# A change to a kernel

A Trainium2 kernel in raw Bass. Each change is traced through the code before it is run; then its result is given, and at the end why.

## The inputs

From the reference program:

~~~python
kernel_name = 'mk_decoder_preln_d1_seqx_r8_d22f24'
~~~

The reference program's inputs, by name, type and shape:

~~~text
x: float32 [16, 128, 256]
ctx_1024: float32 [16, 128, 128]
fside_BxSx2_0: float32 [16, 128, 2]
L0_attn_q_w: float32 [256, 256]
L0_attn_q_b: float32 [256]
L0_attn_k_w: float32 [16, 256]
L0_attn_k_b: float32 [16]
L0_attn_v_w: float32 [16, 256]
L0_attn_v_b: float32 [16]
L0_attn_o_w: float32 [256, 256]
L0_attn_o_b: float32 [256]
L0_xattn_Wq: float32 [256, 256]
L0_xattn_Wkv: float32 [128, 512]
L0_xattn_Wout: float32 [256, 256]
L0_xattn_bout: float32 [256]
L0_ffn_router_w: float32 [16, 256]
L0_ffn_w_gate: float32 [16, 256, 176]
L0_ffn_w_up: float32 [16, 256, 176]
L0_ffn_w_down: float32 [16, 176, 256]
L0_ffn_sh_gate: float32 [256, 704]
L0_ffn_sh_up: float32 [256, 704]
L0_ffn_sh_down: float32 [704, 256]
L0_ffn_sh_gate_w: float32 [256, 1]
~~~

## The kernel

This version passes the check below. Parts that the changes do not touch are left out, as marked.

~~~python
from contextlib import ExitStack
import concourse.bass as bass
from concourse import mybir
F32 = mybir.dt.float32
F32R = mybir.dt.float32r
BF16 = mybir.dt.bfloat16
I32 = mybir.dt.int32
U32 = mybir.dt.uint32
ALU = mybir.AluOpType
ACT = mybir.ActivationFunctionType
AX = mybir.AxisListType
P = 128
NB = 16
D = 256
KC = D // P
# ... lines 16 to 24 left out
NE, TOPK, FE = 16, 4, 176
NSH = 4
TOK = NB * P
TT = 512
NT = TOK // TT
FS = NSH * FE
NCH = -(-FS // P)
UNITS = NCH * NT
ET = 2
EARLY = ET * NCH
FD = FE // 2
NBLK = TOPK * TOK // P + NE - 1
WXW = 4 * FE + 2 * D
# ... lines 38 to 44 stand in the diff
ROUND = 1.5 * 2 ** 23
PI_IN = 3.1415925
def need(eng, sem, value):
    if isinstance(value, int) and value <= 0:
        return
    eng.wait_ge(sem, value)
def by_strip(row):
    return row.rearrange("p (k i y d) -> p y k i d", k=2, i=4, y=2)
def prepare(nc, io, g, tmp):
    early = ExitStack()
    def sb(name, shape, dt=F32):
        return tmp.enter_context(nc.sbuf_tensor(name, shape, dt))
    def sem(name):
        g["spent"].append(early.enter_context(nc.semaphore(name)))
        return g["spent"][-1]
# ... lines 60 to 72 left out
    x, s1, mid, acc = g["x"], g["s1"], g["mid"], g["acc"]
    ident, nident, identb = g["ident"], g["nident"], g["identb"]
    q_in, o_in, kv_in, row_in, pos_in, ob_in, wb_in = (sem(n) for n in ("q_in", "o_in", "kv_in", "row_in", "pos_in", "ob_in", "wb_in"))
    cleared, built, consts = sem("cleared"), sem("built"), sem("consts")
    wT_done, wT_out, turned, trig_done = (sem(n) for n in ("wT_done", "wT_out", "turned", "trig_done"))
    permuted = sem("permuted")
    turned_row = sem("turned_row")
# ... lines 80 to 148 left out
        nc.vector.tensor_copy(g["wr"][:], small[:, 2, :, 0:NE + 1]).then_inc(wT_out, 1)
# ... lines 150 to 223 left out
def self_attention(nc, g, tmp):
    def sb(name, shape, dt=F32):
        return tmp.enter_context(nc.sbuf_tensor(name, shape, dt))
    def sem(name):
        return tmp.enter_context(nc.semaphore(name))
    x, s1, s2, mid, acc = g["x"], g["s1"], g["s2"], g["mid"], g["acc"]
# ... lines 230 to 234 left out
    stats = sb("a_stats", [P, 2, 6])
    mv = sb("a_mv", [P, 2, 2])
    rstd = sb("a_rstd", [P, 2, 2])
    xn = sb("a_xn", [P, 2, D])
# ... lines 239 to 241 left out
    pt = sb("a_pt", [P, 2, 2, 8, P])
    gate = sb("a_gate", [P, 2 * NB])
    sums = sb("a_sums", [P, 512])
# ... lines 245 to 247 left out
    stack_in = [sem(f"stack_in{i}") for i in range(SL)]
    mrow_in = [sem(f"mrow_in{i}") for i in range(2)]
    (init, ln_stats, ln_aggr, eps_done, rstd_done, xn_done, trx_done, xnT_done, proj_done, qkv_out, ob_added, s1_done, max_done,
     mT_done, mT_out, s2_done, exp_done, causal_done, pv_done, sums_out, tb_done, rc_done, o_normed, trO_done, oT_done, out_done,
     x_added, widened, tab_done, tab_out) = (sem("a_" + n) for n in (
        "init", "ln_stats", "ln_aggr", "eps_done", "rstd_done", "xn_done", "trx_done", "xnT_done", "proj_done", "qkv_out", "ob_added",
        "s1_done", "max_done", "mT_done", "mT_out", "s2_done", "exp_done", "causal_done", "pv_done", "sums_out", "tb_done", "rc_done",
# ... lines 255 to 261 stand in the diff
        return min(b, NB - 1) + 1
    def crossed(t):
# ... lines 264 to 266 left out
    def first_bank(i):
        return s2[:, 0, i, :] if i < 2 else s1[:, i - 2, :]
    def second_bank(i):
        return s2[:, i // 2, i % 2, :]
    def sync(sp, c):
        b = c + 1
        if there(b):
            sp.wait_ge(mT_out, b + 1)
# ... lines 275 to 280 left out
    def gpsimd(pool, c):
        for u in range(2):
            if there(c):
                pool.wait_ge(exp_done, 2 * c + u + 1)
# ... lines 285 to 288 left out
        if there(b):
            pool.wait_ge(ln_aggr, b + 1)
            nc.gpsimd.tensor_tensor(rstd[:, b % 2, 0:1], mv[:, b % 2, 1:2], g["ln_eps"][:, 0:1], ALU.add).then_inc(eps_done, 1)
            pool.wait_ge(eps_done, b + 1)
            nc.gpsimd.tensor_tensor(rstd[:, b % 2, 1:2], rstd[:, b % 2, 0:1], g["ln_pow"][:, 0:1], ALU.pow).then_inc(rstd_done, 1)
        b = c + 6
        if there(b):
            pool.wait_ge(xn_done, b + 1)
            if b == 0:
                pool.wait_ge(g["ready"]["wT_out"], 11)
            nc.gpsimd.tensor_tensor(x[:, b, :], x[:, b, :], g["ob"][:, 0, :], ALU.add).then_inc(ob_added, 1)
    def vector(dve, c):
        h = c + 2
        if there(h):
            need(dve, mT_done, h - 1)
            dve.wait_ge(s1_done, h + 1)
            nc.vector.tensor_reduce(mx[:, h % 2, 0:8], s2[:, 0].rearrange("p a (n k) -> p (a n) k", n=4), AX.X, ALU.max).then_inc(max_done, 1)
            nc.vector.tensor_reduce(mx[:, h % 2, 8:16], s1[:].rearrange("p a (n k) -> p (a n) k", n=4), AX.X, ALU.max).then_inc(max_done, 1)
# ... lines 307 to 335 left out
        for n in tables(c + 1):
# ... lines 337 to 339 left out
            for strip in range(4):
                src = trig[:, n // 4, 4 * (n % 4):4 * (n % 4) + 4, :].unsqueeze(3).broadcast_to([P, 4, 4, 8])
# ... lines 342 to 386 left out
    def tensor(pe, c):
# ... lines 388 to 443 left out
                last = nc.tensor.transpose(mid[:, P * q:P * q + P], wide[:, n % 2, q, :], g["ident"][:])
# ... lines 445 to 452 left out
                last = nc.tensor.transpose(s2[:, 1, 1, P * k:P * k + P], o[:, b % 2, P * k:P * k + P], g["ident"][:])
# ... lines 454 to 461 left out
                last = nc.tensor.transpose(s2[:, 1, 0, P * k:P * k + P], xn[:, b % 2, P * k:P * k + P], g["ident"][:])
            last.then_inc(trx_done, 1)
        b = c - 1
        if there(b):
            pe.wait_ge(sums_out, b + 1)
            for i in range(4):
                last = nc.tensor.transpose(acc[:, P * i:P * i + P], sums[:, P * i:P * i + P], g["ident"][:])
            last.then_inc(tb_done, 1)
# ... lines 470 to 492 left out
def cross_attention(nc, io, g, before, tmp):
    def sb(name, shape, dt=F32):
        return tmp.enter_context(nc.sbuf_tensor(name, shape, dt))
    def sem(name):
        return tmp.enter_context(nc.semaphore(name))
    x, s1, s2, mid, acc = g["x"], g["s1"], g["s2"], g["mid"], g["acc"]
    NH = 2 * NB
# ... lines 500 to 506 left out
    stats = sb("b_stats", [P, 2, 6])
    mv = sb("b_mv", [P, 2, 2])
    rstd = sb("b_rstd", [P, 2, 2])
    xn = sb("b_xn", [P, 2, D])
    ctx = sb("b_ctx", [P, 2, CTX])
# ... lines 512 to 519 stand in the diff
    qk_in = [sem(f"qk_in{i}") for i in range(SL)]
    mrow_in = [sem(f"b_mrow_in{i}") for i in range(2)]
    ctx_in = [sem(f"ctx_in{i}") for i in range(2)]
    (zeroed, init, ln_stats, ln_aggr, eps_done, rstd_done, xn_done, trx_done, xcT_done, proj_done, cos_done, sin_done, rot_done,
     ob_added, vp_done, v_out, s1_done, max_done, mT_done, mT_out, s2_done, exp_done, pv_done, sums_out, tb_done, rc_done,
     o_normed, trO_done, oT_done, out_done, x_added) = (sem("b_s_" + n) for n in (
# ... lines 526 to 532 stand in the diff
        return 0 <= h < NH
    def batch(n):
# ... lines 535 to 545 stand in the diff
            sp.dma_start(ctx[:, b % 2, :], io["ctx"][b]).then_inc(ctx_in[b % 2], 16)
        b = turned(c)
        if b is not None:
            sp.wait_ge(mT_out, b + 1)
            sp.dma_start(qk[HD_B:P:32, b % SL, :, 0, :], mT[:, b % 2, :]).then_inc(mrow_in[b % 2], 16)
        b = batch(c + 5)
        if b is not None:
# ... lines 553 to 557 left out
    def gpsimd(pool, c):
        b = batch(c + 8)
        if b is not None:
            pool.wait_ge(ln_aggr, b + 1)
            nc.gpsimd.tensor_tensor(rstd[:, b % 2, 0:1], mv[:, b % 2, 1:2], g["ln_eps"][:, 0:1], ALU.add).then_inc(eps_done, 1)
            pool.wait_ge(eps_done, b + 1)
            nc.gpsimd.tensor_tensor(rstd[:, b % 2, 1:2], rstd[:, b % 2, 0:1], g["ln_pow"][:, 0:1], ALU.pow).then_inc(rstd_done, 1)
        b = batch(c + 5)
        if b is not None:
# ... lines 567 to 570 left out
            nc.gpsimd.tensor_tensor(rot[:, b % 2, 0], by_cos[:, 0], by_sin[:, 1], ALU.subtract).then_inc(rot_done, 1)
            nc.gpsimd.tensor_tensor(rot[:, b % 2, 1], by_cos[:, 1], by_sin[:, 0], ALU.add).then_inc(rot_done, 1)
        b = batch(c + 7)
# ... lines 574 to 579 stand in the diff
            dve.wait_ge(out_done, b + 1)
            dve.wait_ge(ob_added, b + 1)
            nc.vector.tensor_tensor(x[:, b, :], mid[:, 0:D], x[:, b, :], ALU.add).then_inc(x_added, 1)
        b = batch(c + 8)
        if b is not None:
            dve.wait_ge(before["x_added"], b + 1)
            nc.vector.bn_stats(stats[:, b % 2, :], x[:, b, :]).then_inc(ln_stats, 1)
            dve.wait_ge(ln_stats, b + 1)
            need(dve, rstd_done, b - 1)
            nc.vector.bn_aggr(mv[:, b % 2, :], stats[:, b % 2, :]).then_inc(ln_aggr, 1)
        b = batch(c + 5)
        if b is not None:
            dve.wait_ge(proj_done, b + 1)
            need(dve, rot_done, 2 * b)
            for table, dst, done in ((1, by_cos, cos_done), (0, by_sin, sin_done)):
                nc.vector.tensor_tensor(dst[:].rearrange("p a w t -> p (a w) t"), mid[:].rearrange("p (a t) -> p a t", a=4),
                                        g["rope"][:, table, b, :].unsqueeze(1).broadcast_to([P, 4, P]), ALU.mult).then_inc(done, 1)
        b = batch(c + 7)
        if b is not None:
            dve.wait_ge(rstd_done, b + 1)
            need(dve, trx_done, b - 1)
            nc.vector.tensor_scalar(xn[:, b % 2, :], x[:, b, :], mv[:, b % 2, 0:1], rstd[:, b % 2, 1:2],
                                    ALU.subtract, ALU.mult).then_inc(xn_done, 1)
        h = c + 3
        if half(h):
# ... lines 605 to 607 left out
            nc.vector.tensor_reduce(rows[:, 0:2], s2[:, 0].rearrange("p a (n k) -> p a n k", n=4), AX.X, ALU.max).then_inc(max_done, 1)
            nc.vector.tensor_reduce(rows[:, 2:4], s1[:].rearrange("p a (n k) -> p a n k", n=4), AX.X, ALU.max).then_inc(max_done, 1)
        b = batch(c - 2)
        if b is not None:
            dve.wait_ge(tb_done, b + 1)
            need(dve, trO_done, b - 1)
            pv = acc[:].rearrange("p (i n) -> p i n", i=4)[:, :, 0:GW].rearrange("p i (h w) -> p i h w", w=HD_B + 1)
            rcv = rc[:].rearrange("p (i h) -> p i h", i=4)
            nc.vector.reciprocal(rcv, pv[:, :, :, HD_B]).then_inc(rc_done, 1)
# ... lines 617 to 627 stand in the diff
        b = turned(c)
        if b is not None:
# ... lines 630 to 632 left out
            nc.scalar.copy(mT[:, b % 2, :], s1[0:NH_B, 0, 0:P]).then_inc(mT_out, 1)
        exps(c, 1)
        b = batch(c - 2)
# ... lines 636 to 641 stand in the diff
            act.wait_ge(vp_done, b + 1)
            if b == 0:
                act.wait_ge(init, 6)
            need(act, pv_done, 2 * b - 2)
            for u in range(2):
                last = nc.scalar.copy(v[:, b % 2, :, u, :, UH * u:UH * u + HD_B],
                                      s2[:, 1, 0, 0:D].rearrange("p (i u n d) -> p u i n d", i=4, u=2, n=4)[:, u])
            last.then_inc(v_out, 1)
# ... lines 650 to 660 stand in the diff
                return
            if h == 0:
                pe.wait_ge(before["x_added"], NB)
            pe.wait_ge(mrow_in[(h // 2) % 2], 16 * (h // 4 + 1))
            pe.wait_ge(max_done, 2 * min(h + 2, NH - 1) + 1)
            need(pe, exp_done, 2 * h)
# ... lines 667 to 672 stand in the diff
                    pair = qk[rows, (h // 2) % SL, 4 * (h % 2) + n]
                    last = nc.tensor.matmul(second_bank(i)[:, P * n:P * n + P], pair[:, 1, :], pair[:, 0, :], start=(n == 0), stop=(n == 3))
            last.then_inc(s2_done, 1)
        def turn_max(b):
            if b is None:
                return
            pe.wait_ge(max_done, 4 * b + 4)
            nc.tensor.matmul(s1[:, 0, 0:P], mx[:, b % 2, :], g["nident"][:], start=True, stop=True).then_inc(mT_done, 1)
        def values(h):
# ... lines 682 to 684 left out
            if h == 0:
                pe.wait_ge(before["o_normed"], NB)
            pe.wait_ge(exp_done, 2 * h + 2)
# ... lines 688 to 694 left out
            last.then_inc(pv_done, 1)
        def scores(h, c):
# ... lines 697 to 701 left out
            if h == 0:
                pe.wait_ge(before["exp_done"], 2 * NB)
                pe.wait_ge(before["max_done"], 2 * NB)
                pe.wait_ge(before["mT_out"], NB)
            need(pe, max_done, 2 * h)
            need(pe, mT_out, h // 2)
            if half(c):
                pe.wait_ge(exp_done, 2 * c + 1)
# ... lines 710 to 713 left out
            last.then_inc(s1_done, 1)
        shifted(c)
# ... lines 716 to 721 stand in the diff
                pe.wait_ge(exp_done, 2 * c + 2)
            pe.wait_ge(xcT_done, min((c + 6) // 2, NB - 1) + 1)
            nc.tensor.matmul(s2[:, 1, 0, 0:D], xcT[:, b % 4, KC, :], g["wkv"][:, D:2 * D], start=True, stop=True).then_inc(vp_done, 1)
        b = batch(c - 2)
        if b is not None:
# ... lines 727 to 729 left out
            last.then_inc(tb_done, 1)
        b = batch(c + 6)
        if b is not None:
            pe.wait_ge(xcT_done, b + 1)
            need(pe, x_added, (c - 4) // 2 + 1)
            if b == 0:
                pe.wait_ge(before["qkv_out"], NB)
# ... lines 737 to 743 left out
        b = batch(c - 3)
        if b is not None:
            pe.wait_ge(o_normed, b + 1)
            if half(c):
                pe.wait_ge(exp_done, 2 * c + 2)
# ... lines 749 to 754 stand in the diff
            pe.wait_ge(ctx_in[b % 2], 16 * (b // 2 + 1))
            if half(c):
                pe.wait_ge(exp_done, 2 * c + 2)
            if c < 0:
                pe.wait_ge(before["exp_done"], 2 * min(c + BEHIND + 1, NB))
                pe.wait_ge(before["xnT_done"], NB)
            need(pe, v_out, min((c + 1) // 2, NB - 1) + 1)
            for k in range(KC):
                nc.tensor.transpose(s2[:, 1, 0, P * k:P * k + P], xn[:, b % 2, P * k:P * k + P], g["ident"][:])
            nc.tensor.transpose(s2[:, 1, 0, 2 * P:3 * P], ctx[:, b % 2, :], g["ident"][:]).then_inc(trx_done, 1)
# ... lines 765 to 778 left out
    first, last = a["steps"][0], b["steps"][1] + BEHIND
# ... lines 780 to 834 left out
def mixture(nc, io, g, out, tmp):
    def sb(name, shape, dt=F32):
# ... lines 837 to 849 stand in the diff
    stage = sb("stage", [P, 3584])
    sg = sb("silu_gate", [P, 2, TT])
# ... lines 852 to 869 stand in the diff
    top = sb("top", [P, NB, 8])
    red = sb("red", [P, 4, NB])
    comb = sb("comb", [P, NB, NE + 1])
    chosen = sb("chosen", [P, NB + 1, NE])
# ... lines 874 to 888 left out
    iota_i = sb("iota_i", [P, P], I32)
    iota_b = sb("iota_b", [P, P], BF16)
    lane_i = sb("lane_i", [P, 1], I32)
    lane = sb("lane", [P, 1])
# ... lines 893 to 898 left out
    slot_no_i = sb("slot_no_i", [P, NBLK], I32)
    slot_no = sb("slot_no", [P, NBLK])
# ... lines 901 to 913 stand in the diff
    hb = later[:, 4 * D:6 * D].rearrange("p (a n) -> p a n", a=2)
# ... lines 915 to 926 stand in the diff
    (gate_done, up_done, silu_done, up_out, h_done, h_hi, h_lo, down_done, acc_out) = (sem("u_" + n) for n in (
        "gate_done", "up_done", "silu_done", "up_out", "h_done", "h_hi", "h_lo", "down_done", "acc_out"))
    x_in = [sem(f"e_x_in{i}") for i in range(RING)]
    y_sent = [sem(f"e_y_sent{i}") for i in range(RING)]
    (xt_done, xt_out, gu_done, silu_e, h_e, ht_done, ht_out, y_done, y_out) = (sem("e_" + n) for n in (
        "xt_done", "xt_out", "gu_done", "silu", "h", "ht_done", "ht_out", "y_done", "y_out"))
    y_in = [sem(f"y_in{i}") for i in range(NB)]
    y_used, x_final = sem("y_used"), sem("x_final")
    def rows_of(u):
        return FS - P * (NCH - 1) if u % NCH == NCH - 1 else P
    with nc.Block() as block:
        @block.sync
        def _(sp):
# ... lines 940 to 942 left out
            sp.dma_start(raw_d[:, 0:NCH - 1, :], io["sh_down"][0:P * (NCH - 1), :].rearrange("(c p) n -> p c n", p=P)).then_inc(raw_in, 16)
            sp.dma_start(raw_d[0:FS - P * (NCH - 1), NCH - 1, :], io["sh_down"][P * (NCH - 1):FS, :]).then_inc(raw_in, 16)
            def experts(first, n):
                for w, name in enumerate(("w_gate", "w_up")):
                    for k in range(KC):
                        col = 2 * FE * k + FE * w
# ... lines 949 to 957 stand in the diff
            experts(12, 4)
            for i in range(RING):
                sp.wait_ge(y_sent[i], 16 * len(range(i, NBLK, RING)))
            for b in range(NB):
                sp.dma_start(yb[:, b].rearrange("p (j d) -> p j d", j=TOPK),
                             slot_rows[0:TOPK * TOK, :].rearrange("(j b p) d -> b p j d", j=TOPK, p=P)[b]).then_inc(y_in[b], 16)
# ... lines 964 to 966 left out
            for n in range(NB - 4, NB):
                if n < NB - 1:
                    sp.wait_ge(x_final, n + 1)
                else:
                    sp.wait_ge(acc_out, NT)
# ... lines 972 to 974 left out
        def _(pool):
            nc.gpsimd.iota(iota_i[:], [[1, P]], base=0, channel_multiplier=0).then_inc(consts, 1)
            nc.gpsimd.iota(lane_i[:], [[0, 1]], base=0, channel_multiplier=1).then_inc(consts, 1)
            nc.gpsimd.iota(slot_no_i[:], [[P, NBLK]], base=0, channel_multiplier=1).then_inc(consts, 1)
            nc.gpsimd.memset(ones_b[:], 1.0).then_inc(consts, 1)
            nc.gpsimd.memset(lower[:], 0.0).then_inc(consts, 1)
            nc.gpsimd.memset(resets[:], 1.0).then_inc(consts, 1)
            nc.gpsimd.memset(chosen[:, NB, :], 0.0).then_inc(consts, 1)
            pool.wait_ge(consts, 7)
# ... lines 984 to 995 stand in the diff
                nc.gpsimd.tensor_tensor(sgu[:, :, :, 1, P * q:P * q + n].rearrange("p w k n -> p (w k) n"),
                                        raw_gu[:, :, :, P * q:P * q + n].rearrange("p w k n -> p (w k) n"),
                                        sgu[:, :, :, 0, P * q:P * q + n].rearrange("p w k n -> p (w k) n").bitcast(F32), ALU.subtract)
                nc.gpsimd.tensor_tensor(sd[0:n, q, 1, :], raw_d[0:n, q, :], sd[0:n, q, 0, :].bitcast(F32), ALU.subtract).then_inc(w_lo, 1)
            def low_part(u):
# ... lines 1001 to 1003 left out
                nc.gpsimd.tensor_tensor(hlo[0:r, u % 2, :], h[0:r, u % 2, :], hhi[0:r, u % 2, :].bitcast(F32), ALU.subtract).then_inc(h_lo, 1)
# ... lines 1005 to 1008 left out
            def product(u):
# ... lines 1010 to 1012 left out
                nc.gpsimd.tensor_tensor(h[0:r, u % 2, :], h[0:r, u % 2, :], sg[0:r, u % 2, :], ALU.mult).then_inc(h_done, 1)
            for u in range(EARLY + 1):
                if u < EARLY:
# ... lines 1016 to 1023 stand in the diff
                        gather(n)
                if u >= 1:
# ... lines 1026 to 1043 left out
        def _(act):
            def split_hi(q):
                n = rows_of(q)
                if q == 0:
                    act.wait_ge(raw_in, 96)
# ... lines 1049 to 1069 stand in the diff
                need(act, h_done, u - 1)
                nc.scalar.activation(sg[0:r, u % 2, :], s1[0:r, u % 2, :], ACT.Silu).then_inc(silu_done, 1)
                act.wait_ge(up_done, u + 1)
                need(act, h_lo, u - 1)
                nc.scalar.copy(h[0:r, u % 2, :], s2[0:r, u % 2, 0, :]).then_inc(up_out, 1)
            def high_part(u):
                r = rows_of(u)
# ... lines 1077 to 1086 stand in the diff
                if u >= 1:
                    high_part(u - 1)
            act.wait_ge(gate_done, EARLY)
            for i in range(NBLK + 3):
                if i < NBLK:
                    act.wait_ge(xt_done, i + 1)
                    need(act, gu_done, i - 1)
                    nc.scalar.copy(xT[:, i % 2, :], s1[:, i % 2, 0:D]).then_inc(xt_out, 1)
                n = i - 1
                if 0 <= n < NBLK:
                    act.wait_ge(gu_done, n + 1)
                    need(act, h_e, n - 1)
                    nc.scalar.activation(sb_gate[:, n % 2, :], s2[:, n % 2, 0, 0:FE], ACT.Silu).then_inc(silu_e, 1)
                n = i - 3
                if 0 <= n:
# ... lines 1102 to 1104 left out
                    nc.scalar.copy(ys[:, n % RING, :], last2[:, n % 2, 0:D]).then_inc(y_out, 1)
# ... lines 1106 to 1108 left out
                if u > EARLY:
                    high_part(u - 1)
# ... lines 1111 to 1160 stand in the diff
            then(nc.vector.reciprocal(red[:, 1, :], red[:, 1, :]))
            then(nc.vector.tensor_tensor(pr[:, :, 0:NE], pr[:, :, 0:NE], wide(red[:, 1, :]), ALU.mult))
            for b in range(NB):
                last = nc.vector.max(out=top[:, b, :], in_=pr[:, b, 0:NE])
            then(last)
            then(nc.vector.memset(top[:, :, TOPK:8], -1.0))
            for b in range(NB):
                last = nc.vector.match_replace(out=rest[:, b, :], in_to_replace=top[:, b, :], in_values=pr[:, b, :], imm_value=-2.0)
            then(last)
            nc.vector.tensor_scalar(chosen_b[:, 0:NB, :], rest[:, :, 0:NE], -1.5, None, ALU.is_lt)
            nc.vector.tensor_copy(chosen_b[:, NB, :], chosen[:, NB, :]).then_inc(chosen_done, 1)
# ... lines 1172 to 1177 stand in the diff
            then(nc.vector.tensor_copy(padded[:], counts_i[:, 1, :]))
            then(nc.vector.tensor_tensor_scan(ends[:], resets[:, 0, :], padded[:], 0.0, ALU.mult, ALU.add))
            then(nc.vector.tensor_tensor(starts[:], ends[:], padded[:], ALU.subtract))
            then(nc.vector.tensor_tensor(slot[:], ranks[:, 0:NB * NE].rearrange("p (b e) -> p b e", b=NB),
                                         starts[:].unsqueeze(1).broadcast_to([P, NB, NE]), ALU.add))
            for j in range(TOPK):
                then(nc.vector.scalar_tensor_tensor(pick[:], nth[:], float(j + 1), slot[:], ALU.is_equal, ALU.mult))
# ... lines 1185 to 1190 left out
            dve.wait_ge(r_exp, 2)
            then(nc.vector.tensor_scalar(red[:, 3, :], comb[:, :, NE], 1.0, None, ALU.add))
            then(nc.vector.reciprocal(red[:, 3, :], red[:, 3, :]))
            def shared_out(t):
                dve.wait_ge(down_done, NCH * (t + 1))
# ... lines 1196 to 1203 left out
            for grp in range(TOPK * NB // HC):
# ... lines 1205 to 1211 left out
                nc.vector.tensor_scalar(hot_b[:, grp % 3, :, 1, :], hot_b[:, grp % 3, :, 0, :], 0.0, lane[:, 0:1], ALU.is_lt, ALU.mult).then_inc(hot_done, 1)
# ... lines 1213 to 1224 left out
            nc.vector.tensor_scalar(token[:], dest[:], TOK - 1, None, ALU.bitwise_and).then_inc(index_ready, 1)
# ... lines 1226 to 1233 left out
            for i in range(1, NBLK + 2):
                n = i - 1
                if n < NBLK:
                    dve.wait_ge(silu_e, n + 1)
                    need(dve, ht_done, n - 1)
                    nc.vector.tensor_tensor(hb[:, n % 2, 0:FE], s2[:, n % 2, 0, FE:2 * FE], sb_gate[:, n % 2, :], ALU.mult).then_inc(h_e, 1)
                n = i - 2
                if 0 <= n:
                    dve.wait_ge(ht_done, n + 1)
                    need(dve, y_done, n - 1)
                    nc.vector.tensor_copy(hT[0:FD, n % 2, :], s2[0:FD, n % 2, 1, 0:D]).then_inc(ht_out, 1)
            for b in range(NB):
# ... lines 1246 to 1248 left out
                for j in range(TOPK):
                    last = nc.vector.scalar_tensor_tensor(x[:, b, :], yb[:, b, D * j:D * j + D], share[:, j, b:b + 1], x[:, b, :], ALU.mult, ALU.add)
                    if j < TOPK - 1:
                        then(last)
                last.then_inc(y_used if b >= BT * (NT - 1) else x_final, 1)
            dve.wait_ge(y_used, BT)
# ... lines 1255 to 1288 stand in the diff
                        need(pe, up_out, u - 1)
                    for k in range(KC):
                        cols = slice(P * q, P * q + r)
                        nc.tensor.matmul(ps, sgu[:, w, k, 0, cols], xhi[t][:, k, :], start=(k == 0), stop=False)
                        nc.tensor.matmul(ps, sgu[:, w, k, 0, cols], xlo[t][:, k, :], start=False, stop=False)
                        last = nc.tensor.matmul(ps, sgu[:, w, k, 1, cols], xhi[t][:, k, :], start=False, stop=(k == KC - 1))
# ... lines 1295 to 1307 left out
            def rank_sums():
                pe.wait_ge(chosen_done, 1)
                pe.wait_ge(consts, 9)
                nc.tensor.matmul(ranks, lower[:], chosen_b[:].rearrange("p b e -> p (b e)"), start=True, stop=False)
                for b in range(NB):
                    last = nc.tensor.matmul(last2[:, 0, NE * (b + 1):NE * (NB + 1)].rearrange("p (b e) -> p b e", e=NE), ones_b[:],
                                            chosen_b[:, b, :].unsqueeze(1).broadcast_to([P, NB - b, NE]), start=False, stop=(b == NB - 1))
                last.then_inc(ranks_done, 1)
            def table_part(grp):
                pe.wait_ge(hot_done, grp + 1)
                pe.wait_ge(r_exp, 2)
                for q in range(HC):
                    c = HC * grp + q
                    last = nc.tensor.matmul(table_ps, hot_r[:, grp % 3, q, :], hot_b[:, grp % 3, q].rearrange("p w n -> p (w n)"),
# ... lines 1322 to 1331 stand in the diff
                    down(u - 2)
            def block_weights(i):
# ... lines 1334 to 1338 left out
            for i in range(NBLK + 3):
# ... lines 1340 to 1355 left out
                if 0 <= n < NBLK:
                    if n == 0:
                        pe.wait_ge(acc_out, ET)
# ... lines 1359 to 1364 left out
                if 0 <= n:
# ... lines 1366 to 1368 left out
                    for k in range(2):
                        col = 4 * FE + D * k
# ... lines 1371 to 1380 left out
def build(nc, io, out):
    with ExitStack() as ctx:
        def sb(name, shape, dt=F32):
            return ctx.enter_context(nc.sbuf_tensor(name, shape, dt))
        g = {
            "x": sb("x_sb", [P, NB, D]),
            "ident": sb("ident", [P, P]), "nident": sb("nident", [P, P]), "identb": sb("identb", [P, P], BF16),
            "ln_eps": sb("ln_eps", [P, 4]), "ln_pow": sb("ln_pow", [P, 4]), "zero": sb("zero", [P, 4]),
            "wr": sb("wr", [P, KC, NE + 1]),
            "s1": ctx.enter_context(nc.psum_tensor("s1", [P, 2, 512], F32)),
            "s2": ctx.enter_context(nc.psum_tensor("s2", [P, 2, 2, 512], F32)),
# ... lines 1392 to 1397 stand in the diff
            def sa(name, shape, dt=F32):
                return att.enter_context(nc.sbuf_tensor(name, shape, dt))
# ... lines 1400 to 1406 left out
                "gather": sa("gather", [P, 8 * (HD_B + 1)]),
                "mask_q": sa("mask_q", [P, 4, P], BF16),
# ... lines 1409 to 1414 stand in the diff
        ("k_w", "L0_attn_k_w"), ("k_b", "L0_attn_k_b"), ("v_w", "L0_attn_v_w"), ("v_b", "L0_attn_v_b"),
        ("o_w", "L0_attn_o_w"), ("o_b", "L0_attn_o_b"), ("Wq", "L0_xattn_Wq"), ("Wkv", "L0_xattn_Wkv"),
# ... lines 1417 to 1435 left out
~~~

## The check

Each version is built for the chip and then run in the instruction-level simulator with its race detector on. The run must end, and the outputs must be finite and agree with the reference within bounds. A version can fail by a data race, a semaphore race, a deadlock, NaN or inf, wrong values, a read of memory that it has not written, or a refusal by the build. The simulator fills memory that was never written with NaN and refuses most reads of bytes that still belong to an earlier tile.

## Change 1, to the kernel above

~~~diff
--- before.py
+++ after.py
@@ -38,7 +38,7 @@
 HC = 8
 RING = 8
 AHEAD_G = 6
-RANK_AT, TABLE_AT, OUT_AT = 3, 6, 3
+RANK_AT, TABLE_AT, OUT_AT = 0, 3, 6
 FREQ1 = 10000.0 ** -0.5
 TWO_PI_HI = 6.28125
 TWO_PI_LO = 2 * 3.141592653589793 - 6.28125
@@ -255,7 +255,7 @@
         "o_normed", "trO_done", "oT_done", "out_done", "x_added", "widened", "tab_done", "tab_out"))
     FIRST, LAST = -7, NB + 1
     g["self"] = {"init": init, "mx": mx, "v": v, "exp_done": exp_done, "x_added": x_added, "xnT_done": xnT_done, "qkv_out": qkv_out,
-                 "max_done": max_done, "mT_out": mT_out, "o_normed": o_normed, "steps": (FIRST, LAST)}
+                 "max_done": max_done, "mT_out": mT_out, "pt": pt, "pv_done": pv_done, "sums": sums, "tb_done": tb_done, "o_normed": o_normed, "steps": (FIRST, LAST)}
     def there(b):
         return 0 <= b < NB
     def upto(b):
@@ -512,8 +512,14 @@
     xcT = sb("b_xcT", [P, 4, KC + 1, P])
     mx = sb("b_mx", [P, 2, P])
     mT = sb("b_mT", [NH_B, 2, P])
-    pt = sb("b_pt", [P, 2, 2, 8, P])
-    sums = sb("b_sums", [P, 512])
+    pt = before["pt"]
+    sums = before["sums"]
+    xe = sb("e_xn", [P, 2, D])
+    xeT = sb("e_xnT", [P, 2, KC, P])
+    e_stats = sb("e_stats", [P, 2, 6])
+    e_mv = sb("e_mv", [P, 2, 2])
+    e_rstd = sb("e_rstd", [P, 2, 2])
+    xhi, xlo, logits = g["xhi"], g["xlo"], g["logits"]
     rc = sb("b_rc", [P, NH_B])
     o = sb("b_o", [P, 2, D])
     oT = sb("b_oT", [P, 2, KC, P])
@@ -526,7 +532,10 @@
         "zeroed", "init", "ln_stats", "ln_aggr", "eps_done", "rstd_done", "xn_done", "trx_done", "xcT_done", "proj_done", "cos_done",
         "sin_done", "rot_done", "ob_added", "vp_done", "v_out", "s1_done", "max_done", "mT_done", "mT_out", "s2_done", "exp_done",
         "pv_done", "sums_out", "tb_done", "rc_done", "o_normed", "trO_done", "oT_done", "out_done", "x_added"))
-    FIRST, LAST = -8, NH + 2
+    e_stored = [sem(f"e_stored{i}") for i in range(2)]
+    (e_ln_stats, e_ln_aggr, e_eps_done, e_rstd_done, e_xn_done, e_trx_done, e_full, e_lo, e_logit_done, e_logit_out) = (sem("e_" + n) for n in (
+        "ln_stats", "ln_aggr", "eps_done", "rstd_done", "xn_done", "trx_done", "full", "lo", "logit_done", "logit_out"))
+    FIRST, LAST = -8, NH + 6
     STACK = 16 * 8
     g["cross"] = {"init": init, "zeroed": zeroed, "mx": mx, "qk": qk, "v": v, "xcT_done": xcT_done, "steps": (FIRST, LAST)}
     def half(h):
@@ -535,11 +544,20 @@
         return n // 2 if n % 2 == 0 and 0 <= n < NH else None
     def turned(c):
         return (c + 1) // 2 if c % 2 and -1 <= c < NH - 1 else None
+    def columns(tile, b):
+        return tile[b // 4][:, :, P * (b % 4):P * (b % 4) + P]
     def first_bank(i):
         return s2[:, 0, i, :] if i < 2 else s1[:, i - 2, :]
     def second_bank(i):
         return s2[:, i // 2, i % 2, :]
     def sync(sp, c):
+        b = batch(c - 6)
+        if b is not None:
+            sp.wait_ge(e_xn_done, b + 1)
+            sp.dma_start(g["normed_rows"][P * b:P * b + P, :], xe[:, b % 2, :]).then_inc(e_stored[b % 2], 16)
+        if c == LAST:
+            for i in range(2):
+                sp.wait_ge(e_stored[i], 16 * NB // 2)
         b = batch(c + 8)
         if b is not None:
             need(sp, trx_done, b - 1)
@@ -574,6 +592,12 @@
         if b is not None:
             pool.wait_ge(xn_done, b + 1)
             nc.gpsimd.tensor_tensor(x[:, b, :], x[:, b, :], g["ob"][:, 1, :], ALU.add).then_inc(ob_added, 1)
+        b = batch(c - 5)
+        if b is not None:
+            pool.wait_ge(e_ln_aggr, b + 1)
+            nc.gpsimd.tensor_tensor(e_rstd[:, b % 2, 0:1], e_mv[:, b % 2, 1:2], g["ln_eps"][:, 0:1], ALU.add).then_inc(e_eps_done, 1)
+            pool.wait_ge(e_eps_done, b + 1)
+            nc.gpsimd.tensor_tensor(e_rstd[:, b % 2, 1:2], e_rstd[:, b % 2, 0:1], g["ln_pow"][:, 0:1], ALU.pow).then_inc(e_rstd_done, 1)
     def vector(dve, c):
         b = batch(c - 4)
         if b is not None:
@@ -617,11 +641,32 @@
             dve.wait_ge(rc_done, b + 1)
             nc.vector.tensor_tensor(o[:, b % 2, :].rearrange("p (i h d) -> p i h d", i=4, h=8), pv[:, :, :, 0:HD_B],
                                     rcv.unsqueeze(3).broadcast_to([P, 4, 8, HD_B]), ALU.mult).then_inc(o_normed, 1)
+        b = batch(c - 5)
+        if b is not None:
+            dve.wait_ge(x_added, b + 1)
+            nc.vector.bn_stats(e_stats[:, b % 2, :], x[:, b, :]).then_inc(e_ln_stats, 1)
+            dve.wait_ge(e_ln_stats, b + 1)
+            need(dve, e_rstd_done, b - 1)
+            nc.vector.bn_aggr(e_mv[:, b % 2, :], e_stats[:, b % 2, :]).then_inc(e_ln_aggr, 1)
+        b = batch(c - 6)
+        if b is not None:
+            dve.wait_ge(e_rstd_done, b + 1)
+            need(dve, e_trx_done, b - 1)
+            if b >= 2:
+                dve.wait_ge(e_stored[b % 2], 16 * (b // 2))
+            nc.vector.tensor_scalar(xe[:, b % 2, :], x[:, b, :], e_mv[:, b % 2, 0:1], e_rstd[:, b % 2, 1:2],
+                                    ALU.subtract, ALU.mult).then_inc(e_xn_done, 1)
+        b = batch(c - 8)
+        if b is not None:
+            dve.wait_ge(e_full, 2 * b + 2)
+            nc.vector.tensor_tensor(columns(xlo, b), xeT[:, b % 2], columns(xhi, b).bitcast(F32), ALU.subtract).then_inc(e_lo, 1)
     def scalar(act, c):
         def exps(c, u):
             if half(c):
                 act.wait_ge(s2_done, c + 1)
                 need(act, pv_done, c - 1)
+                if c == 0:
+                    act.wait_ge(before["pv_done"], NB)
                 nc.scalar.activation(pt[:, c % 2, u].rearrange("p h q -> p (h q)"), s2[:, u].rearrange("p a n -> p (a n)"),
                                      ACT.Exp, scale=HD_B ** -0.5).then_inc(exp_done, 1)
         exps(c, 0)
@@ -636,6 +681,8 @@
         if b is not None:
             act.wait_ge(pv_done, 2 * b + 2)
             need(act, tb_done, b)
+            if b == 0:
+                act.wait_ge(before["tb_done"], NB)
             nc.scalar.copy(sums[:], acc[:]).then_inc(sums_out, 1)
         b = batch(c + 2)
         if b is not None:
@@ -650,11 +697,24 @@
         b = batch(c - 3)
         if b is not None:
             act.wait_ge(trO_done, b + 1)
+            need(act, e_trx_done, (c - 7) // 2 + 1)
             nc.scalar.copy(oT[:, b % 2].rearrange("p k t -> p (k t)"), s2[:, 1, 1, 0:D]).then_inc(oT_done, 1)
         b = batch(c + 7)
         if b is not None:
             act.wait_ge(trx_done, b + 1)
             nc.scalar.copy(xcT[:, b % 4].rearrange("p k t -> p (k t)"), s2[:, 1, 0, 0:3 * P]).then_inc(xcT_done, 1)
+        b = batch(c - 7)
+        if b is not None:
+            act.wait_ge(e_trx_done, b + 1)
+            need(act, e_logit_done, b - 1)
+            need(act, e_lo, b - 1)
+            turned_e = s2[:, 1, 1, D:2 * D].rearrange("p (k t) -> p k t", k=KC)
+            nc.scalar.copy(xeT[:, b % 2], turned_e).then_inc(e_full, 1)
+            nc.scalar.copy(columns(xhi, b), turned_e).then_inc(e_full, 1)
+        b = batch(c - 8)
+        if b is not None:
+            act.wait_ge(e_logit_done, b + 1)
+            nc.scalar.copy(logits[:, b, :], s2[:, 1, 0, 3 * P:3 * P + NE + 1]).then_inc(e_logit_out, 1)
     def tensor(pe, c):
         def shifted(h):
             if not half(h):
@@ -667,6 +727,8 @@
             need(pe, v_out, min((h + 1) // 2, NB - 1) + 1)
             need(pe, xcT_done, min((h + 6) // 2, NB - 1) + 1)
             need(pe, oT_done, (h - 4) // 2 + 1)
+            need(pe, e_full, 2 * ((h - 8) // 2 + 1))
+            need(pe, e_logit_out, (h - 9) // 2 + 1)
             for n in range(4):
                 for i in range(4):
                     rows = slice(32 * i, 32 * i + HD_B + 1)
@@ -716,6 +778,14 @@
         turn_max(turned(c))
         values(c - 1)
         scores(c + 3, c)
+        b = batch(c - 8)
+        if b is not None:
+            pe.wait_ge(e_full, 2 * b + 2)
+            if half(c):
+                pe.wait_ge(exp_done, 2 * c + 2)
+            for k in range(KC):
+                last = nc.tensor.matmul(s2[:, 1, 0, 3 * P:3 * P + NE + 1], xeT[:, b % 2, k, :], g["wr"][:, k, :], start=(k == 0), stop=(k == KC - 1))
+            last.then_inc(e_logit_done, 1)
         b = batch(c + 2)
         if b is not None:
             if half(c):
@@ -749,6 +819,15 @@
             for k in range(KC):
                 last = nc.tensor.transpose(s2[:, 1, 1, P * k:P * k + P], o[:, b % 2, P * k:P * k + P], g["ident"][:])
             last.then_inc(trO_done, 1)
+        b = batch(c - 7)
+        if b is not None:
+            pe.wait_ge(e_xn_done, b + 1)
+            if half(c):
+                pe.wait_ge(exp_done, 2 * c + 2)
+            need(pe, e_full, 2 * b)
+            for k in range(KC):
+                last = nc.tensor.transpose(s2[:, 1, 1, D + P * k:D + P * k + P], xe[:, b % 2, P * k:P * k + P], g["ident"][:])
+            last.then_inc(e_trx_done, 1)
         b = batch(c + 7)
         if b is not None:
             pe.wait_ge(xn_done, b + 1)
@@ -837,13 +916,11 @@
         return tmp.enter_context(nc.sbuf_tensor(name, shape, dt))
     def sem(name):
         return tmp.enter_context(nc.semaphore(name))
+    early, later = sb("routed_in", [P, ET * KC * TT]), sb("routed_out", [P, ET * KC * TT])
     x, ident, s1, s2, last2 = g["x"], g["ident"], g["s1"], g["s2"], g["last2"]
     BT = TT // P
-    NR = NB // BT
-    normed_rows = nc.dram_tensor("normed_rows", [TOK, D], F32, kind="Internal").ap()
+    normed_rows, logits = g["normed_rows"], g["logits"]
     slot_rows = nc.dram_tensor("slot_rows", [TOPK * TOK + NBLK * P, D], F32, kind="Internal").ap()
-    late_hi = sb("late_hi", [P, NT - ET, KC, TT], F32R)
-    late_lo = sb("late_lo", [P, NT - ET, KC, TT], F32R)
     wx = sb("wx", [P, NE, WXW])
     sgu = sb("sgu", [P, 2, KC, 2, FS], F32R)
     sd = sb("sd", [P, NCH, 2, D], F32R)
@@ -852,18 +929,12 @@
     h = sb("h_full", [P, 2, TT])
     hhi = sb("h_hi", [P, 2, TT], F32R)
     hlo = sb("h_lo", [P, 2, TT], F32R)
-    xn = stage[:, 0:2 * BT * D].rearrange("p (a i d) -> p a i d", a=2, i=BT)
-    xf = stage[:, 2048:3072].rearrange("p (k t) -> p k t", k=KC)
-    lgT = stage[0:NE + 1, 3072:3584]
     hot = stage[:].bitcast(BF16)
     hot_r = hot[:, 0:3 * HC * P].rearrange("p (a c r) -> p a c r", a=3, c=HC)
     hot_b = hot[:, 3 * HC * P:3 * HC * (P + 2 * NBLK)].rearrange("p (a c w n) -> p a c w n", a=3, c=HC, w=2)
     raw = wx[:, NE - 4:NE].rearrange("p e n -> p (e n)")
     raw_gu = raw[:, 0:2 * KC * FS].rearrange("p (w k n) -> p w k n", w=2, k=KC)
     raw_d = raw[:, 2 * KC * FS:2 * KC * FS + NCH * D].rearrange("p (c n) -> p c n", c=NCH)
-    stats = sb("m_stats", [P, NB, 6])
-    mv = sb("m_mv", [P, NB, 2])
-    rstd = sb("m_rstd", [P, 2, NB])
     lg = sb("lg", [P, NB, NE])
     pr = sb("pr", [P, NB, NE + 4])
     rest = sb("rest", [P, NB, NE + 4])
@@ -901,13 +972,7 @@
     passed = hot[0:1, 0:NBLK * NE].rearrange("p (n e) -> p n e", e=NE)
     expert = sb("expert", [1, NBLK])
     expert_i = sb("expert_i", [1, NBLK], I32)
-    with ExitStack() as first_half:
-        early_hi = first_half.enter_context(nc.sbuf_tensor("early_hi", [P, ET, KC, TT], F32R))
-        early_lo = first_half.enter_context(nc.sbuf_tensor("early_lo", [P, ET, KC, TT], F32R))
-    xhi = [early_hi[:, t] if t < ET else late_hi[:, t - ET] for t in range(NT)]
-    xlo = [early_lo[:, t] if t < ET else late_lo[:, t - ET] for t in range(NT)]
-    early = sb("routed_in", [P, ET * KC * TT])
-    later = sb("routed_out", [P, ET * KC * TT])
+    xhi, xlo = g["xhi"], g["xlo"]
     xg = early[:, 0:RING * D].rearrange("p (a n) -> p a n", a=RING)
     xT = later[:, 0:2 * D].rearrange("p (a n) -> p a n", a=2)
     hT = later[:, 2 * D:4 * D].rearrange("p (a n) -> p a n", a=2)
@@ -915,12 +980,9 @@
     sb_gate = later[:, 6 * D:6 * D + 2 * FE].rearrange("p (a n) -> p a n", a=2)
     ys = stage[:, 0:RING * D].rearrange("p (a n) -> p a n", a=RING)
     yb = wx[:].rearrange("p e n -> p (e n)")[:, 0:NB * TOPK * D].rearrange("p (b n) -> p b n", b=NB)
-    logits_ps, ranks = last2[:, 1, :], last2[:, 0, 0:(NB + 1) * NE]
+    ranks = last2[:, 0, 0:(NB + 1) * NE]
     table_ps = last2[:, 1, 0:2 * NBLK]
     stored, raw_in, w_in = sem("stored"), sem("raw_in"), sem("w_in2")
-    (ln_stats, ln_aggr, eps_done, rstd_done, xn_done, trx_done, x_full, x_hi, x_lo, lgT_done, lgT_out, logit_done) = (sem("m_" + n) for n in (
-        "ln_stats", "ln_aggr", "eps_done", "rstd_done", "xn_done", "trx_done", "x_full", "x_hi", "x_lo", "lgT_done", "lgT_out", "logit_done"))
-    xn_stored = [sem(f"xn_stored{i}") for i in range(2)]
     r_dve, r_exp, w_hi, w_lo = sem("r_dve"), sem("r_exp"), sem("w_hi"), sem("w_lo")
     (consts, chosen_done, ranks_done, hot_done, hot_used, index_ready) = (sem("d_" + n) for n in (
         "consts", "chosen_done", "ranks_done", "hot_done", "hot_used", "index_ready"))
@@ -949,9 +1011,6 @@
                         sp.dma_start(wx[:, first:first + n, col:col + FE], io[name][first:first + n, P * k:P * k + P, :].rearrange("e p i -> p e i")).then_inc(w_in, 16)
                 sp.dma_start(wx[0:FD, first:first + n, 4 * FE:4 * FE + D], io["w_down"][first:first + n, 0:FD, :].rearrange("e p n -> p e n")).then_inc(w_in, 16)
                 sp.dma_start(wx[0:FD, first:first + n, 4 * FE + D:WXW], io["w_down"][first:first + n, FD:FE, :].rearrange("e p n -> p e n")).then_inc(w_in, 16)
-            for n in range(NR):
-                sp.wait_ge(xn_done, n + 1)
-                sp.dma_start(normed_rows[TT * n:TT * n + TT, :].rearrange("(i p) d -> p i d", p=P), xn[:, n % 2]).then_inc(xn_stored[n % 2], 16)
             experts(0, 6)
             experts(6, 6)
             sp.wait_ge(w_lo, NCH)
@@ -984,12 +1043,6 @@
             nc.gpsimd.affine_select(out=lower[:], in_=lower[:], compare_op=ALU.is_ge, fill=1.0, base=0,
                                     pattern=[[-1, P]], channel_multiplier=1).then_inc(consts, 1)
             nc.gpsimd.memset(resets[:, :, 0:1], 0.0).then_inc(consts, 1)
-            for n in range(NR):
-                four = slice(BT * n, BT * n + BT)
-                pool.wait_ge(ln_aggr, BT * n + BT)
-                nc.gpsimd.tensor_tensor(rstd[:, 0, four], mv[:, four, 1], g["ln_eps"][:, 0:1].broadcast_to([P, BT]), ALU.add).then_inc(eps_done, 1)
-                pool.wait_ge(eps_done, n + 1)
-                nc.gpsimd.tensor_tensor(rstd[:, 1, four], rstd[:, 0, four], g["ln_pow"][:, 0:1].broadcast_to([P, BT]), ALU.pow).then_inc(rstd_done, 1)
             for q in range(NCH):
                 n = rows_of(q)
                 pool.wait_ge(w_hi, q + 1)
@@ -1016,8 +1069,6 @@
                     product(u)
                 else:
                     pool.wait_ge(index_ready, 1)
-                    for a in range(2):
-                        pool.wait_ge(xn_stored[a], 16 * NR // 2)
                     for n in range(AHEAD_G):
                         if n % 4 == 0:
                             pool.wait_ge(up_done, NCH * (n // 4 + 1))
@@ -1049,21 +1100,6 @@
                 nc.scalar.copy(sgu[:, :, :, 0, P * q:P * q + n].rearrange("p w k n -> p (w k) n"),
                                raw_gu[:, :, :, P * q:P * q + n].rearrange("p w k n -> p (w k) n"))
                 nc.scalar.copy(sd[0:n, q, 0, :], raw_d[0:n, q, :]).then_inc(w_hi, 1)
-            for n in range(NR):
-                if n:
-                    act.wait_ge(lgT_done, n)
-                    act.wait_ge(x_lo, n)
-                for a in range(2):
-                    act.wait_ge(trx_done, 2 * n + a + 1)
-                    src = s1[:, a, :].rearrange("p (i k t) -> p i k t", i=2, k=KC)
-                    nc.scalar.copy(xf[:, :, 2 * P * a:2 * P * a + 2 * P].rearrange("p k (i t) -> p i k t", i=2), src).then_inc(x_full, 1)
-                    nc.scalar.copy(xhi[n][:, :, 2 * P * a:2 * P * a + 2 * P].rearrange("p k (i t) -> p i k t", i=2), src).then_inc(x_hi, 1)
-                if n >= 1:
-                    split_hi(2 * n - 2)
-                    split_hi(2 * n - 1)
-                act.wait_ge(lgT_done, n + 1)
-                need(act, logit_done, n)
-                nc.scalar.copy(lgT, s2[0:NE + 1, 0, 0, :]).then_inc(lgT_out, 1)
             def unit_out(u):
                 r = rows_of(u)
                 act.wait_ge(gate_done, u + 1)
@@ -1077,10 +1113,11 @@
                 act.wait_ge(h_done, u + 1)
                 need(act, down_done, u - 1)
                 nc.scalar.copy(hhi[0:r, u % 2, :], h[0:r, u % 2, :]).then_inc(h_hi, 1)
-            act.wait_ge(r_dve, 2)
+            act.wait_ge(r_dve, 3)
             nc.scalar.activation(pr[:, :, 0:NE], lg[:], ACT.Exp).then_inc(r_exp, 1)
-            nc.scalar.activation(comb[:, :, NE], logits_ps[:, 0:NB * (NE + 1)].rearrange("p (b e) -> p b e", b=NB)[:, :, NE],
-                                 ACT.Exp, scale=-1.0).then_inc(r_exp, 1)
+            nc.scalar.activation(comb[:, :, NE], logits[:, :, NE], ACT.Exp, scale=-1.0).then_inc(r_exp, 1)
+            for q in range(NCH):
+                split_hi(q)
             for u in range(EARLY + 1):
                 if u < EARLY:
                     unit_out(u)
@@ -1111,50 +1148,15 @@
         @block.vector
         def _(dve):
             nc.vector.memset(pr[:, :, NE:NE + 4], -1.0).then_inc(r_dve, 1)
-            def moments(n):
-                for b in range(BT * n, BT * n + BT):
-                    nc.vector.bn_stats(stats[:, b, :], x[:, b, :]).then_inc(ln_stats, 1)
-                dve.wait_ge(ln_stats, BT * n + BT)
-                for b in range(BT * n, BT * n + BT):
-                    nc.vector.bn_aggr(mv[:, b, :], stats[:, b, :]).then_inc(ln_aggr, 1)
-            def normalised(n):
-                dve.wait_ge(rstd_done, n + 1)
-                need(dve, trx_done, 2 * (n - 1))
-                if n >= 2:
-                    dve.wait_ge(xn_stored[n % 2], 16)
-                for i in range(BT):
-                    b = BT * n + i
-                    last = nc.vector.tensor_scalar(xn[:, n % 2, i, :], x[:, b, :], mv[:, b, 0:1], rstd[:, 1, b:b + 1], ALU.subtract, ALU.mult)
-                last.then_inc(xn_done, 1)
-            def lo_parts(n):
-                dve.wait_ge(x_hi, 2 * n + 2)
-                dve.wait_ge(x_full, 2 * n + 2)
-                nc.vector.tensor_tensor(xlo[n], xf, xhi[n].bitcast(F32), ALU.subtract).then_inc(x_lo, 1)
-            moments(0)
-            for n in range(NR):
-                if n + 1 < NR:
-                    moments(n + 1)
-                normalised(n)
-                if n:
-                    lo_parts(n - 1)
-            dve.wait_ge(consts, 9)
-            nc.vector.tensor_copy(iota_b[:], iota_i[:])
-            nc.vector.tensor_copy(lane[:], lane_i[:])
-            nc.vector.tensor_copy(slot_no[:], slot_no_i[:])
-            lo_parts(NR - 1)
-            for a in range(2):
-                dve.wait_ge(xn_stored[a], 16 * NR // 2)
             made = [1]
             def then(ins):
                 made[0] += 1
                 ins.then_inc(r_dve, 1)
                 dve.wait_ge(r_dve, made[0])
-            lps = logits_ps[:, 0:NB * (NE + 1)].rearrange("p (b e) -> p b e", b=NB)[:, :, 0:NE]
+            lps = logits[:, :, 0:NE]
             wide = lambda a: a.unsqueeze(2).broadcast_to([P, NB, NE])
             flat = lambda a: a.rearrange("p b e -> p (b e)")
-            dve.wait_ge(logit_done, NR)
-            nc.vector.tensor_reduce(red[:, 0, :], lps, AX.X, ALU.max).then_inc(ln_stats, 1)
-            dve.wait_ge(ln_stats, NB + 1)
+            then(nc.vector.tensor_reduce(red[:, 0, :], lps, AX.X, ALU.max))
             then(nc.vector.tensor_tensor(lg[:], lps, wide(red[:, 0, :]), ALU.subtract))
             dve.wait_ge(r_exp, 1)
             then(nc.vector.tensor_reduce(red[:, 1, :], pr[:, :, 0:NE], AX.X, ALU.add))
@@ -1172,6 +1174,10 @@
             then(nc.vector.tensor_scalar(chosen[:, 0:NB, :], rest[:, :, 0:NE], -1.5, None, ALU.is_lt))
             then(nc.vector.tensor_tensor_scan(flat(nth[:]), flat(resets[:]), flat(chosen[:, 0:NB, :]), 0.0, ALU.mult, ALU.add))
             then(nc.vector.tensor_tensor(nth[:], nth[:], chosen[:, 0:NB, :], ALU.mult))
+            dve.wait_ge(consts, 9)
+            nc.vector.tensor_copy(iota_b[:], iota_i[:])
+            nc.vector.tensor_copy(lane[:], lane_i[:])
+            nc.vector.tensor_copy(slot_no[:], slot_no_i[:])
             dve.wait_ge(ranks_done, 1)
             then(nc.vector.tensor_scalar(counts_i[:, 0, :], ranks[:, NB * NE:(NB + 1) * NE], float(P - 1), None, ALU.add))
             then(nc.vector.tensor_scalar(counts_i[:, 1, :], counts_i[:, 0, :], 7, 7, ALU.arith_shift_right, ALU.logical_shift_left))
@@ -1255,34 +1261,10 @@
             shared_out(NT - 1)
         @block.tensor
         def _(pe):
-            def transposes(n):
-                pe.wait_ge(xn_done, n + 1)
-                need(pe, x_hi, 2 * n)
-                for a in range(2):
-                    for i in range(2):
-                        for k in range(KC):
-                            last = nc.tensor.transpose(s1[:, a, D * i + P * k:D * i + P * k + P], xn[:, n % 2, 2 * a + i, P * k:P * k + P], ident[:])
-                    last.then_inc(trx_done, 1)
-            transposes(0)
-            for n in range(NR):
-                pe.wait_ge(x_full, 2 * n + 2)
-                need(pe, lgT_out, n)
-                for k in range(KC):
-                    last = nc.tensor.matmul(s2[0:NE + 1, 0, 0, :], g["wr"][:, k, :], xf[:, k, :], start=(k == 0), stop=(k == KC - 1))
-                last.then_inc(lgT_done, 1)
-                if n + 1 < NR:
-                    transposes(n + 1)
-                pe.wait_ge(lgT_out, n + 1)
-                for i in range(BT):
-                    col = (NE + 1) * (BT * n + i)
-                    last = nc.tensor.transpose(logits_ps[:, col:col + NE + 1], lgT[:, P * i:P * i + P], ident[0:NE + 1, 0:NE + 1])
-                last.then_inc(logit_done, 1)
             def hidden(u):
                 t, q, r = u // NCH, u % NCH, rows_of(u)
                 if t == 0:
                     pe.wait_ge(w_lo, q + 1)
-                pe.wait_ge(x_lo, NR)
-                pe.wait_ge(x_hi, 2 * NR)
                 need(pe, silu_done, u - 1)
                 for w, ps, done in ((0, s1[0:r, u % 2, :], gate_done), (1, s2[0:r, u % 2, 0, :], up_done)):
                     if w == 1:
@@ -1322,10 +1304,10 @@
                                             start=(c == 0), stop=(c == TOPK * NB - 1))
                 last.then_inc(hot_used, 1)
             for u in range(EARLY + 2):
+                if u == RANK_AT:
+                    rank_sums()
                 if u < EARLY:
                     hidden(u)
-                if u == RANK_AT:
-                    rank_sums()
                 if TABLE_AT <= u < TABLE_AT + TOPK * NB // HC:
                     table_part(u - TABLE_AT)
                 if u >= 2:
@@ -1392,6 +1374,14 @@
             "spent": [],
             "x_in": [ctx.enter_context(nc.semaphore(n)) for n in ("first_x_in", "rest_x_in")],
         }
+        late_hi, late_lo = sb("late_hi", [P, NT - ET, KC, TT], F32R), sb("late_lo", [P, NT - ET, KC, TT], F32R)
+        g["logits"] = sb("logits", [P, NB, NE + 1])
+        g["normed_rows"] = nc.dram_tensor("normed_rows", [TOK, D], F32, kind="Internal").ap()
+        first_half = ExitStack()
+        early_hi = first_half.enter_context(nc.sbuf_tensor("early_hi", [P, ET, KC, TT], F32R))
+        early_lo = first_half.enter_context(nc.sbuf_tensor("early_lo", [P, ET, KC, TT], F32R))
+        g["xhi"] = [early_hi[:, t] if t < ET else late_hi[:, t - ET] for t in range(NT)]
+        g["xlo"] = [early_lo[:, t] if t < ET else late_lo[:, t - ET] for t in range(NT)]
         last2 = ctx.enter_context(nc.psum_tensor("last2", [P, 2, 512], F32))
         g["last2"], g["mid"], g["acc"] = last2, last2[:, 0, :], last2[:, 1, :]
         with ExitStack() as att:
@@ -1409,6 +1399,7 @@
             })
             with ExitStack() as tmp:
                 attention(nc, io, g, tmp)
+        first_half.close()
         with ExitStack() as tmp:
             mixture(nc, io, g, out, tmp)
 _INS = [("x", "x"), ("ctx", "ctx_1024"), ("pos", "fside_BxSx2_0"), ("q_w", "L0_attn_q_w"), ("q_b", "L0_attn_q_b"),
~~~

### Trace

1. The hunks in order.
 - Constants: `RANK_AT, TABLE_AT, OUT_AT` become 0, 3, 6.
 - Self: `g["self"]` exports `pt`, `pv_done`, `sums`, `tb_done`.
 - Cross buffers: `pt` and `sums` are shared with self; new `xe`, `xeT`, `e_stats`, `e_mv`, `e_rstd`; twelve new semaphores; LAST = NH+6 = 38.
 - Cross sync: stores of `xe` to `normed_rows`.
 - Cross gpsimd: eps add and pow.
 - Cross vector: stats, normalise, `xlo`.
 - Cross scalar: waits on self's `pv_done` and `tb_done`, copies to `xeT`, `xhi`, `logits`.
 - Cross tensor: logit matmul into `s2[:,1,0,384:401]`, transposes into `s2[:,1,1,256:512]`, two waits in `shifted`.
 - Mixture: the norm, transpose and logit stages go; `early`/`later` are allocated first; `split_hi` runs in one loop; `act.wait_ge(r_dve, 3)`; the DVE constant wait and three copies move down; `rank_sums` comes before `hidden`.
 - Build: `late_*`, `early_*`, `logits`, `normed_rows` are created; `first_half.close()` follows attention.

2. Is the step range long enough? NH = 32. Logits of b = 15 need c-8 = 30, so c = 38 = LAST. The old LAST, 34, was exactly what `batch(c - 4)` needed for b = 15, so LAST is executed. It closes.

3. Shared `pt`: cross ACT at c = 0 waits `before["pv_done"]` >= NB before its first write, and ACT's later writes come after that in its queue. Shared `sums`: the write for b = 0 waits `before["tb_done"]` >= NB, and self increments `tb_done` once per batch after its four transposes. The unit of self's `pv_done` is in a left-out line, so that count is not judged.

4. Bank `s2[:,1,1]`, odd c. PE does trO, then the new transposes, while ACT's `oT` copy could read the same bank. Can they collide? The Trainium skill's PSUM page calls two engines on one bank and quadrant at once an error. ACT waits `need(act, e_trx_done, (c - 7) // 2 + 1)`: c = 7 gives 1, c = 33 gives 14, just the batch transposed in that step; c = 5 gives 0, when there is none. The transposes wait `exp_done` 2c+2 while c < 32. The next writer, `shifted(c+1)`, waits `e_full` 2b+2. At the tail, trO at c = 33 follows the c = 32 logit matmul, which waited `e_full` 26, batch 12's value. No collision.

5. Bank `s2[:,1,0]`, even c. The logit matmul is followed on PE by the vp matmul, while ACT copies logits. On ACT the `v` copy waits `vp_done` before the logits copy comes up in its FIFO, so the vp write is finished by then. `shifted(9)` waits `e_logit_out` (9-9)//2+1 = 1. After h = 31, the matmul at c = 34 waits `e_full` 28, raised by ACT at step 33 behind the logits copy of step 32. It closes.

6. The new LN chain, b = 0, 1, then 15. `bn_stats` waits `x_added` b+1; `bn_aggr` waits `e_rstd_done` b-1; Pool waits `e_ln_aggr` b+1, adds, waits, takes pow. `xe[b%2]` waits `e_trx_done` b-1 and, from b = 2, `e_stored[b%2]` 16*(b//2): b = 2 needs 16, b = 15 needs 112 on slot 1. Each slot has one store in flight, so its semaphore is not shared by two DMAs. SP ends with 128 on each, which is eight stores. SP's wait on `e_xn_done` comes before the ctx load of the same step, but DVE's normalise of that step needs only earlier stores and no ctx of that step. No cycle.

7. `xeT`, `xhi`, `xlo`: ACT waits `e_logit_done` b-1 and `e_lo` b-1 before it overwrites slot b%2; DVE waits `e_full` 2b+2. `columns` gives [P, 2, 128] for b = 0..15, matching `turned_e`. `g["wr"]` is now read inside attention: DVE wrote it with a `wT_out` increment; Pool waits `wT_out` 11 before `ob_added`, DVE waits `ob_added` before `x_added`, and that leads through `e_xn_done`, `e_trx_done`, `e_full` to the matmul. Whether 11 includes that copy rests on left-out lines, but DVE's queue also places the copy far earlier.

8. Space. In mixture `logits` adds 1088 bytes and the removed moments give back 640; the `early`/`later` pair has the 8 KiB sizes of the closed `early_*`. Attention grows more (32 KiB of splits, minus 18 KiB shared, plus small tiles); its total cannot be formed from what is printed.

9. Mixture ACT and `r_dve`: the memset makes it 1, the `then` reduce 2, the subtract 3. ACT's wait for 3 matches, then `r_exp` reaches 1 and 2. `split_hi` still covers q = 0..5. `rank_sums` waits `chosen_done` and `consts` 9, and neither needs `hidden`, so placing it at u = 0 makes no cycle there.

10. The moved wait. Formerly `dve.wait_ge(consts, 9)` stood ahead of all the routing work. Now it stands after the multiply of `nth`. Which Pool-written constants are read above it?
 - `nc.vector.tensor_copy(chosen_b[:, NB, :], chosen[:, NB, :])` reads what Pool writes by `nc.gpsimd.memset(chosen[:, NB, :], 0.0)`, one of the `consts` increments.
 - `tensor_tensor_scan(flat(nth[:]), flat(resets[:]), ...)` reads `resets`, which Pool fills with 1.0 and then sets to 0.0 in column 0, the last `consts` increment.

11. Does another path order them? DVE's waits in mixture before those lines are its own `r_dve` counts and `r_exp` 1. ACT raises `r_exp` after `r_dve` 3 alone; it has not waited on Pool. The inputs (`logits`, `pr`, `top`, `rest`) come from attention, ACT and DVE. The removed waits on `rstd_done` would have tied DVE to Pool, and they went with the norm stage. The lines between the block's start and the scan are all printed, and none waits on `consts`. The Trainium skill's architecture page says the engines run in parallel and synchronise only through semaphores.

12. What results? Pool has nine short instructions, against DVE's reductions, sixteen `max` and sixteen `match_replace`, so the bytes probably arrive in time and the values may be right. The accesses are still unordered: a cross-engine write and read of `chosen[:, NB, :]` and of `resets`. A race detector reports that even if the bytes arrive in time.

13. Weighing. The attention pipeline holds at each place traced, with the left-out counts and the space total as residual doubt. The missing order between Pool's memsets and DVE's reads is present on every schedule. Forecast: a data race on `chosen[:, NB, :]`, with `resets` next.

Verdict before the run: it fails with a data race (chance of passing: 7 in 100).

### Result

The version failed with a data race.

~~~text
RaceCondition: Single-core race (core 0)
READ(chosen) without proper synchronization with prior op WRITE(chosen) which is Pool instruction #256, but this READ is only synchronized with Pool instructions through #249.
Prior Instruction I-6806 :  PL Memset out=[dt.float32@chosen_set+256:[[272, 128], [1, 16]]] mode=Const constant=0  update:S[d_consts]++1
Current Instruction I-8580 : DVE TensorCopy out=[dt.bfloat16@chosen_b_set+256:[[272, 128], [1, 16]]] in=[dt.float32@chosen_set+256:[[272, 128], [1, 16]]]  update:S[d_chosen_done]++1
~~~

## Trying a fix

Steps 10 and 11 found it. The read is DVE's I-8580, the copy of `chosen[:, NB, :]`; the write is Pool's I-6806, instruction #256, while DVE is ordered only through #249. The moved wait must precede that copy, which also covers the scan's `resets`.

~~~diff
--- before.py
+++ after.py
@@ -1170,4 +1170,5 @@
                 last = nc.vector.match_replace(out=rest[:, b, :], in_to_replace=top[:, b, :], in_values=pr[:, b, :], imm_value=-2.0)
             then(last)
+            dve.wait_ge(consts, 9)
             nc.vector.tensor_scalar(chosen_b[:, 0:NB, :], rest[:, :, 0:NE], -1.5, None, ALU.is_lt)
             nc.vector.tensor_copy(chosen_b[:, NB, :], chosen[:, NB, :]).then_inc(chosen_done, 1)
@@ -1175,5 +1176,4 @@
             then(nc.vector.tensor_tensor_scan(flat(nth[:]), flat(resets[:]), flat(chosen[:, 0:NB, :]), 0.0, ALU.mult, ALU.add))
             then(nc.vector.tensor_tensor(nth[:], nth[:], chosen[:, 0:NB, :], ALU.mult))
-            dve.wait_ge(consts, 9)
             nc.vector.tensor_copy(iota_b[:], iota_i[:])
             nc.vector.tensor_copy(lane[:], lane_i[:])
~~~

The count 9 covers all of Pool's constants, so the reads of `chosen[:, NB, :]`, `resets` and the three integer tiles are all ordered. Pool reaches 9 waiting only on its own first seven, so no cycle arises, and nothing is allocated. The remaining risk is a second fault hidden behind this one, in the new order of `rank_sums`, the table parts and `shared_out`, whose bodies are partly left out. Chance of passing: 85 in 100.

The patched version passed the check.

The run confirms the pair and that the wait for 9 ahead of the `chosen_b` writes is enough for the whole check; the patched version was not run on a chip. The `resets` order was not tested alone. The patch cures the fault and keeps the rest of the change. DVE gives up doing the routing writes and the scan before Pool's constants are finished. The head of the block, where the wait's old place falls now that the norm stage is gone, should also do; that was not run.

## Why change 1 failed

The case is decided by a rule from the Trainium skill's architecture page: engines run in parallel and only semaphores order them.

Before the change, `dve.wait_ge(consts, 9)` stood ahead of all the routing work and so protected both reads. DVE's waits on `rstd_done` tied it to Pool as well, since Pool raised that semaphore after all nine constants.

On a chip. There is no order here either: stale bytes would corrupt the ranks, though the memsets probably land early (not run).

The trace in hindsight. Step 10 decided it by listing which Pool-written constants are read above the moved wait; step 11 ruled out another path to Pool. Recounted: nine `consts` increments, `chosen` the seventh, the `resets` column the ninth, `r_dve` 1, 2, 3, `e_full` 26 and 28, and 1088 against 640 bytes.

Steps 3 and 7 rested partly on left-out counts and step 8 on an unformed space total. The patched version differs from the failing one only in the place of the wait, so the check accepts those. The `resets` read was not named by the message; the patched version orders it too.

To carry over. When a wait on a constants semaphore is moved down a queue, or a removed stage takes cross-engine waits with it, list every constant read above the new position and find what still orders each read after its writer.
